# A change to a kernel

A Trainium2 kernel in raw Bass. Each change is traced through the code before it is run; then its result is given, and at the end why.

## The inputs

From the reference program:

~~~python
kernel_name = 'mk_seq_postln_d2_jaxref_r4_e9c903'
~~~

The reference program's inputs, by name, type and shape:

~~~text
L0_attn_x: float32 [8, 512, 256]
L0_attn_Wqkv: float32 [256, 768]
L0_attn_Wproj: float32 [256, 256]
L0_attn_bproj: float32 [256]
L0_attn_alpha: float32 [16]
L0_attn_beta: float32 [16]
L0_attn_gamma: float32 [16]
L0_attn_A: float32 [4, 32, 32]
L0_attn_Wphi1: float32 [4, 32, 16]
L0_attn_bphi1: float32 [4, 16]
L0_attn_Wphi2: float32 [4, 16, 4]
L0_attn_bphi2: float32 [4, 4]
L0_attn_Wpsi1: float32 [4, 32, 32]
L0_attn_bpsi1: float32 [4, 32]
L0_attn_ln_g: float32 [4, 32]
L0_attn_ln_b: float32 [4, 32]
L0_attn_Wpsi2: float32 [4, 32, 4]
L0_attn_bpsi2: float32 [4, 4]
L0_attn_mixing: float32 [4]
L0_attn_temp_scale: float32 []
L0_ffn_slot_query: float32 [1, 16, 256]
L0_ffn_d_Wq: float32 [256, 256]
L0_ffn_d_Wk: float32 [256, 256]
L0_ffn_d_Wv: float32 [256, 256]
L0_ffn_d_Wo: float32 [256, 256]
L0_ffn_d_bq: float32 [256]
L0_ffn_d_bk: float32 [256]
L0_ffn_d_bv: float32 [256]
L0_ffn_d_bo: float32 [256]
L0_ffn_c_Wq: float32 [256, 256]
L0_ffn_c_Wk: float32 [256, 256]
L0_ffn_c_Wv: float32 [256, 256]
L0_ffn_c_Wo: float32 [256, 256]
L0_ffn_c_bq: float32 [256]
L0_ffn_c_bk: float32 [256]
L0_ffn_c_bv: float32 [256]
L0_ffn_c_bo: float32 [256]
L0_ffn_e_ln_g: float32 [16, 256]
L0_ffn_e_ln_b: float32 [16, 256]
L0_ffn_e_W1: float32 [16, 256, 1024]
L0_ffn_e_b1: float32 [16, 1024]
L0_ffn_e_Wg: float32 [16, 256, 1024]
L0_ffn_e_bg: float32 [16, 1024]
L0_ffn_e_W2: float32 [16, 1024, 256]
L0_ffn_e_b2: float32 [16, 256]
L1_attn_Wq: float32 [256, 256]
L1_attn_Wk: float32 [256, 256]
L1_attn_Wv: float32 [256, 256]
L1_attn_Wo: float32 [256, 256]
L1_attn_gn_weight: float32 [256]
L1_attn_gn_bias: float32 [256]
L1_ffn_wqkv: float32 [2, 256, 1536]
L1_ffn_q_scale: float32 [2, 64]
L1_ffn_k_scale: float32 [2, 64]
L1_ffn_wo: float32 [2, 512, 256]
L1_ffn_ln_g: float32 [2, 256]
L1_ffn_ln_b: float32 [2, 256]
L1_ffn_w1: float32 [2, 256, 1364]
L1_ffn_b1: float32 [2, 1364]
L1_ffn_w2: float32 [2, 682, 256]
L1_ffn_b2: float32 [2, 256]
~~~

## The kernel

This version passes the check below. Parts that the changes do not touch are left out, as marked.

~~~python
import concourse.bass as bass
from concourse import mybir
from contextlib import ExitStack
F32 = mybir.dt.float32
BF16 = mybir.dt.bfloat16
ACT = mybir.ActivationFunctionType
ALU = mybir.AluOpType
AX = mybir.AxisListType
P = 128
SEQS, TOKENS, CH = 8, 512, 256
TILES = TOKENS // P
CHUNKS = CH // P
EPS = 1e-5
def split(ap, *sizes):
    names = "abcd"[:len(sizes)]
    return ap.rearrange(f"p ({' '.join(names)}) -> p {' '.join(names)}", **dict(zip(names, sizes)))
# ... lines 17 to 24 left out
        self.e, self.s, self.continues, self.seen = e, s, continues, {}
    def wait_ge(self, sem, value):
        if isinstance(sem, str):
            value += self.continues.get(sem, ("", 0))[1] if value else 0
            sem = self.s[sem]
        if value > self.seen.get(id(sem), 0):
            self.seen[id(sem)] = value
            self.e.wait_ge(sem, value)
class Chain:
    def __init__(self, sem):
        self.sem, self.n = sem, 0
    def up(self):
        self.n += 1
        return self.sem
class Ring:
    def __init__(self, banks, uses, counts):
        self.banks, self.place, self.uses, self.counts = banks, {u: n for n, u in enumerate(uses)}, uses, counts
# ... lines 42 to 47 left out
        kind, unit, index = self.uses[n]
# ... lines 49 to 52 left out
        self.arena, self.at, self.end = arena, at, end
    def take(self, n):
        at = self.at
# ... lines 56 to 58 left out
UNITS, UNIT, HALF, HD1, H1 = 32, 4, 8, 16, 16
STACK, ROWS = 96, 8
LAG = 2
def tasks1():
    at = {(u, t): [] for u in range(-LAG, UNITS) for t in range(TILES)}
    gates = iter(range(9))
    for u in range(-1, 5):
        for t in (1, 3):
            for k in gates:
                at[u, t].append(("gate", 0, k))
                break
    for k in range(SEQS):
        if k + 1 < SEQS:
            for h in (0, 1):
                for side in (0, 1):
                    at[4 * k + 2 * h, side].append(("qk", 2 * k + 2 + h, side))
            for t, step in enumerate(((4 * k + 1, 0), (4 * k + 1, 2), (4 * k + 1, 3), (4 * k + 3, 1))):
# ... lines 76 to 85 stand in the diff
            if k + 1 < SEQS:
                at[4 * k + 4, 0].append(("apply", b, 0))
                at[4 * k + 4, 1].append(("turn0", b, 0))
                at[4 * k + 4, 3].append(("turn1", b, 0))
    for n, step in enumerate(((3, 0), (3, 2), (3, 3))):
        at[step].append(("slot", 0, n))
    return at
GATE_IN, GATE_OUT = (1, 2, 3, 4, 5, 6, 8, 12, 14), (2, 3, 4, 5, 6, 7, 9, 13, 15)
# ... lines 94 to 100 stand in the diff
    def layout1(self):
        nc, r = self.nc, Columns(self.arena, self.R, self.END)
        self.w1qkv = split(r.take(1536), CHUNKS, 3, CH)
        self.whole = [r.take(2 * TOKENS) for _ in range(2)]
        self.parts = [split(r.take(3 * TOKENS // 2).bitcast(BF16), 3, TOKENS) for _ in range(2)]
        self.rows16 = [r.take(TOKENS // 2).bitcast(BF16) for _ in range(2)]
        values = [r.take(TILES * H1 * 32)]
        self.ex = [split(r.take(UNIT * TOKENS), UNIT, TOKENS) for _ in range(3)]
        values.append(r.take(TILES * H1 * 32))
        self.values = [split(v, TILES, H1, 32) for v in values]
        self.stack = [r.take(2 * UNIT * TOKENS // 2) for _ in range(4)]
        self.shift16 = [split(r.take(TILES * ROWS * UNIT // 2).bitcast(BF16), TILES, ROWS, UNIT) for _ in range(4)]
        self.maxima = [r.take(32) for _ in range(2)]
        assert r.at >= self.R + 11296 + 2048 * EARLY2
        self.w1proj = split(r.take(1024), 4, CH)
        setup = r.take(160)
        self.alpha = setup[:, 0:2]
        self.beta16 = split(setup[:, 2:34].bitcast(BF16)[:, 0:48], 3, H1)
        self.brest = split(setup[:, 40:72], 2, H1)
        self.factor = split(r.take(32), 4, SEQS)
        self.sums = [r.take(4 * TOKENS) for _ in range(2)]
# ... lines 122 to 124 left out
        r.at = here
        g = r.take(16 + 9 * P)
        self.wqk = split(r.take(1024), CHUNKS, H1, 2 * HD1)
        self.g_mean = split(g[:, 0:16], CHUNKS, SEQS)
        self.g_flat = g[:, 0:16]
        self.g_area = [g[:, 16 + i * P:16 + (i + 1) * P] for i in range(9)]
        self.meet, self.const = split(r.take(512), CHUNKS, 256), r.take(16)[:, 0:2]
        once = self.sums[1]
        self.slot_w = [split(once[:, at:at + 512], CHUNKS, CH) for at in (0, 512)]
        self.q_blk, self.q_T = split(once[:, 1024:1536], CHUNKS, 16, 16), split(once[:, 1536:1568], CHUNKS, 16)
        self.stacks_dram = nc.dram_tensor("stacks", (2 * SEQS, 2, STACK, HALF * TOKENS), BF16).ap()
        self.shift_dram = nc.dram_tensor("shifts", (UNITS, ROWS * UNIT, TOKENS), BF16).ap()
# ... lines 137 to 152 left out
    def tensor1(self, e, w):
# ... lines 154 to 156 left out
        before = None
        for u, t in self.steps1():
            for j in range(UNIT):
                n = u + LAG
                if n < UNITS:
                    k = (n * TILES + t) * UNIT + j
                    stack = split(self.stack[n % 4].bitcast(BF16), 2, UNIT, TOKENS)
# ... lines 164 to 166 left out
                    e.matmul(self.psum[:, k % 3], stack[0:STACK, 0, j, t * P:(t + 1) * P], stack[0:STACK, 1, j, :],
                             start=True, stop=True).then_inc(s["a_max"], 1)
                if u >= 0:
                    k = (u * TILES + t) * UNIT + j
                    stack = split(self.stack[u % 4].bitcast(BF16), 2, UNIT, TOKENS)
                    w.wait_ge("a_shl%d" % (u % 4), 16 * (u // 4 + 1))
                    if k >= 2:
                        w.wait_ge("a_e", k - 1)
                    e.matmul(self.psum[:, 3 + k % 2], stack[:, 1, j, t * P:(t + 1) * P], stack[:, 0, j, :],
                             start=True, stop=True).then_inc(s["a_exp"], 1)
# ... lines 177 to 184 left out
        for kind, unit, index in TAIL:
# ... lines 186 to 189 left out
    def tensor1_values(self, e, w, u, t):
        s, b, g, k = self.s, u // 4, u % 4, u * TILES + t
        ex, v, bank = self.ex[k % 3], self.values[b % 2], self.psum[:, 5 + u % 2]
        w.wait_ge("a_e", 4 * k + 4)
        w.wait_ge("a_vr", 4 * b + 4)
# ... lines 195 to 198 left out
        i.then_inc(s["a_av"], 1)
    def tensor1_task(self, e, w, kind, unit, index):
        s = self.s
        if kind not in MISC:
# ... lines 203 to 205 left out
        if emptied and emptied[0] == "a_gated":
            w.wait_ge("a_gated", GATE_OUT[emptied[1] - 1])
        elif emptied and emptied[0] == "slot":
            w.wait_ge(("s_blk", "s_met", "s_con")[emptied[1]], 1)
        elif emptied:
            w.wait_ge(*emptied)
        if kind == "qk":
            b, c = divmod(unit, 2)
            w.wait_ge("l_wqkv", 16)
# ... lines 215 to 217 left out
            i.then_inc(s["a_qk"], 1)
        elif kind == "v":
# ... lines 220 to 222 left out
            i.then_inc(s["a_v"], 1)
        elif kind == "shift":
# ... lines 225 to 228 left out
            i.then_inc(s["a_shift"], 1)
        elif kind == "proj":
            sums = self.sums[unit % 2]
            w.wait_ge("a_scale", 4 * unit + 4)
            w.wait_ge("l_wproj", 16)
# ... lines 234 to 236 left out
            i.then_inc(s["a_proj"], 1)
        elif kind == "turn0" or kind == "turn1":
            c = 1 if kind == "turn1" else 0
            w.wait_ge("a_norm", unit + 1)
# ... lines 241 to 245 left out
        elif kind == "slot":
            flat = lambda ap: ap.rearrange("p h s -> p (h s)")
            w.wait_ge("l_slot", 32)
# ... lines 249 to 259 left out
    def tensor1_gate(self, e, w, k, bank):
        s, S = self.s, self.S
        ax, hid, phi, psi, dev, sq, rs, pg, psi2 = self.g_area
        qk = ax
        w.wait_ge("a_gated", GATE_IN[k])
        w.wait_ge("l_small", 16)
        if k == 0:
            w.wait_ge("l_wqk", 16)
# ... lines 268 to 288 left out
        i.then_inc(s["a_gate"], 1)
    def scalar1(self, e, w):
# ... lines 291 to 293 left out
        for u, t in self.steps1():
            if u >= 0:
                ex = self.ex[(u * TILES + t) % 3]
                for j in range(UNIT):
                    k = (u * TILES + t) * UNIT + j
                    w.wait_ge("a_exp", k + 1)
                    if u * TILES + t >= 3:
                        w.wait_ge("a_av", u * TILES + t - 2)
                    e.activation(ex[:, j], self.psum[:, 3 + k % 2], ACT.Exp).then_inc(s["a_e"], 1)
            if t == 1 and 0 <= u + 1 < UNITS:
                n = u + 1
                w.wait_ge("a_shift", n + 1)
                if n >= 2:
                    w.wait_ge("a_sho%d" % (n % 2), 16 * (n // 2))
                e.activation(self.rows16[n % 2][0:ROWS * UNIT], self.psum[0:ROWS * UNIT, 7], ACT.Copy).then_inc(s["a_rows"], 1)
            for task in self.at1[u, t]:
                self.scalar1_task(e, w, *task)
        for kind, unit, index in TAIL:
# ... lines 312 to 315 left out
    def scalar1_task(self, e, w, kind, unit, index):
        s, S, bank = self.s, self.S, self.psum[:, 7]
        if kind == "qk":
            n = 2 * unit + index
            w.wait_ge("a_qk", n + 1)
# ... lines 321 to 325 left out
            if index == 0:
                w.wait_ge("a_setup", 1)
                e.activation(whole, bank, ACT.Copy, scale=self.alpha[:, unit % 2:unit % 2 + 1]).then_inc(s["a_whole"], 1)
            else:
                e.activation(whole, bank, ACT.Copy).then_inc(s["a_whole"], 1)
        elif kind == "v":
            w.wait_ge("a_v", 4 * unit + index + 1)
            w.wait_ge("a_made_p", 2)
            if unit >= 2:
                w.wait_ge("a_av", 16 * (unit - 1))
            e.activation(self.values[unit % 2][:, index, :, 0:HD1], split(bank[:, 0:CH], H1, HD1), ACT.Copy).then_inc(s["a_vr"], 1)
        elif kind == "turn1":
            w.wait_ge("a_put1", unit + 1)
            e.activation(self.xT[:, unit, 1, 1:], bank, ACT.Copy).then_inc(s["a_xTa"], 1)
        elif kind == "slot" and index == 1:
            w.wait_ge("s_mm", 2)
            e.activation(self.meet.rearrange("p a b -> p (a b)"), bank, ACT.Copy).then_inc(s["s_met"], 1)
# ... lines 343 to 348 stand in the diff
                w.wait_ge("a_gate", 2)
                w.wait_ge("l_small", 16)
                e.activation(hid, bank[:, 0:P], ACT.Silu, bias=S("a_bphi1")).then_inc(s["a_gated"], 1)
            elif index == 6:
                w.wait_ge("a_gated", 9)
                e.activation(sq, rs, ACT.Sqrt).then_inc(s["a_gated"], 1)
                w.wait_ge("a_gated", 11)
                e.activation(pg, dev, ACT.Gelu).then_inc(s["a_gated"], 1)
    def vector1(self, e, w):
        s, S = self.s, self.S
        own = self.own1 = Chain(s["a_dve"])
        w.wait_ge("l_keep", 16)
        e.tensor_scalar(self.alpha, S("a_alpha"), HD1 ** -0.5 / 0.72, None, ALU.mult).then_inc(s["a_setup"], 1)
        e.tensor_copy(self.ident16, self.ident).then_inc(own.up(), 1)
# ... lines 363 to 367 left out
        before = None
        for u, t in self.steps1():
            n = u + LAG
            if n < UNITS:
                mx = split(self.maxima[n % 2][:, 0:16], TILES, UNIT)
                for j in range(UNIT):
                    k = (n * TILES + t) * UNIT + j
                    w.wait_ge("a_max", k + 1)
                    e.tensor_reduce(mx[:, t, j:j + 1], self.psum[:, k % 3], AX.X, ALU.max, negate=True).then_inc(s["a_m"], 1)
# ... lines 377 to 381 left out
            if t == TILES - 1 and n < UNITS:
                self.vector1_shift(e, w, n)
        self.vector1_aside(e, w, UNITS - 1)
        for kind, unit, index in TAIL:
# ... lines 386 to 389 left out
    def vector1_setup(self, e, w):
        s, S, own = self.s, self.S, self.own1
        beta, rest = self.beta16, self.brest
        e.tensor_copy(beta[:, 0], S("a_beta")).then_inc(own.up(), 1)
        w.wait_ge(own.sem, own.n)
        e.tensor_tensor(rest[:, 0], S("a_beta"), beta[:, 0], ALU.subtract).then_inc(own.up(), 1)
        w.wait_ge(own.sem, own.n)
        e.tensor_copy(beta[:, 1], rest[:, 0]).then_inc(own.up(), 1)
        w.wait_ge(own.sem, own.n)
# ... lines 399 to 409 stand in the diff
            for n in range(3):
                e.tensor_copy(self.shift16[g][:, :, 2 + n], repeated(beta[:, n, 4 * g:4 * g + 4], TILES)).then_inc(own.up(), 1)
    def vector1_aside(self, e, w, u):
        s, b, g = self.s, u // 4, u % 4
        w.wait_ge("a_av", 4 * u + 4)
        if g == 0 and b >= 2:
            w.wait_ge("a_proj", 4 * (b - 1))
        e.tensor_copy(self.sums[b % 2][:, g * TOKENS:(g + 1) * TOKENS], self.psum[:, 5 + u % 2]).then_inc(s["a_out"], 1)
    def vector1_shift(self, e, w, n):
        s, own, g = self.s, self.own1, n % 4
        mx, rest = (split(self.maxima[n % 2][:, at:at + 16], TILES, UNIT) for at in (0, 16))
        out = self.shift16[g]
        w.wait_ge("a_m", 16 * (n + 1))
        e.tensor_tensor(mx, mx, repeated(self.S("a_beta")[:, 4 * g:4 * g + 4], TILES), ALU.subtract).then_inc(own.up(), 1)
        if n >= 4:
            w.wait_ge("a_shift", n - 3)
        w.wait_ge(own.sem, own.n)
        e.tensor_copy(out[:, :, 0], mx).then_inc(own.up(), 1)
        w.wait_ge(own.sem, own.n)
        e.tensor_tensor(rest, mx, out[:, :, 0], ALU.subtract).then_inc(own.up(), 1)
        w.wait_ge(own.sem, own.n)
        e.tensor_copy(out[:, :, 1], rest).then_inc(s["a_prep"], 1)
    def vector1_task(self, e, w, kind, unit, index):
        s, own, bank = self.s, self.own1, self.psum[:, 7]
        if kind == "qk" and unit < 2:
            self.cut1(e, w, own, s["a_cutv"], unit, index)
        elif kind == "inverse":
            w.wait_ge("a_den_l", 16 * (unit + 1))
            e.reciprocal(self.few, self.few).then_inc(s["a_inv"], 1)
        elif kind == "scale":
            sums = self.sums[unit % 2]
            w.wait_ge("a_inv_l", 64 * (unit + 1))
            w.wait_ge("a_gated", 15)
            for g in (2 * index, 2 * index + 1):
                cols = slice(g * TOKENS, (g + 1) * TOKENS)
                e.scalar_tensor_tensor(sums[:, cols], sums[:, cols], self.factor[:, g, unit:unit + 1], self.dens[:, cols],
                                       ALU.mult, ALU.mult).then_inc(s["a_scale"], 1)
        elif kind == "proj":
            x = self.x_nat[:, unit, index]
            w.wait_ge("a_proj", 4 * unit + index + 1)
            w.wait_ge("a_bias", unit + 1)
            e.tensor_tensor(x, x, bank[:, 0:CH], ALU.add).then_inc(s["a_x"], 1)
        elif kind == "norm":
            self.stats_of(e, w, "a_x", [4 * unit + t + 1 for t in range(TILES)], self.norm1[unit % 2], self.x_nat[:, unit], s["a_stat"])
        elif kind == "apply":
            w.wait_ge("a_rstd", unit + 1)
            self.normalise(e, self.norm1[unit % 2], self.x_nat[:, unit], s["a_norm"])
        elif kind == "turn0":
            w.wait_ge("a_put0", unit + 1)
            e.tensor_copy(self.xT[:, unit, 0, 1:], bank).then_inc(s["a_xTd"], 1)
        elif kind == "gate":
            self.vector1_gate(e, w, index, bank)
        elif kind == "slot" and index == 0:
            head_of = split(self.S("head_of"), CHUNKS, 16)
            w.wait_ge("s_mm", 1)
            for f in range(CHUNKS):
                e.tensor_scalar(self.q_T[:, f], bank[:, f * 16:f * 16 + 16], self.S("d_bq")[:, f:f + 1], 0.25, ALU.add, ALU.mult).then_inc(own.up(), 1)
# ... lines 467 to 470 left out
        elif kind == "slot" and index == 2:
            w.wait_ge("s_mm", 3)
            e.tensor_copy(self.const, bank[:, 0:2]).then_inc(s["s_con"], 1)
    def cut1(self, e, w, own, done, half, side):
        s, n = self.s, 2 * half + side
        whole, left, part = self.whole[n % 2][:, 0:TOKENS], self.whole[n % 2][:, TOKENS:], self.parts[n % 2]
        w.wait_ge("a_whole", n + 1)
        if n >= 2:
            w.wait_ge("a_st%d" % (n % 2), 48 * (n // 2))
        e.tensor_copy(part[:, 0], whole).then_inc(own.up(), 1)
        w.wait_ge(own.sem, own.n)
        e.tensor_tensor(left, whole, part[:, 0], ALU.subtract).then_inc(own.up(), 1)
        w.wait_ge(own.sem, own.n)
        e.tensor_copy(part[:, 1], left).then_inc(own.up(), 1)
        w.wait_ge(own.sem, own.n)
        e.tensor_tensor(part[:, 2], left, part[:, 1], ALU.subtract).then_inc(done, 1)
# ... lines 487 to 500 stand in the diff
            e.tensor_scalar(phi[0:16], bank[0:16, 0:P], S("a_bphi2")[0:16], None, ALU.add).then_inc(gated, 1)
        elif k == 3:
            e.tensor_copy(hid, bank[:, 0:P]).then_inc(gated, 1)
        elif k == 4:
            e.tensor_scalar(psi, bank[:, 0:P], S("a_bpsi1"), None, ALU.add).then_inc(gated, 1)
        elif k == 5:
            e.scalar_tensor_tensor(dev, bank[:, 0:P], -1.0 / 32, psi, ALU.mult, ALU.add).then_inc(gated, 1)
            w.wait_ge(gated, 7)
            e.tensor_tensor(sq, dev, dev, ALU.mult).then_inc(gated, 1)
        elif k == 6:
            e.tensor_scalar(rs, bank[:, 0:P], 1.0 / 32, EPS, ALU.mult, ALU.add).then_inc(gated, 1)
            w.wait_ge(gated, 10)
            e.reciprocal(rs, sq).then_inc(own.up(), 1)
            w.wait_ge(own.sem, own.n)
            e.tensor_tensor(dev, dev, rs, ALU.mult).then_inc(own.up(), 1)
            w.wait_ge(own.sem, own.n)
            e.tensor_scalar(dev, dev, S("a_lng"), S("a_lnb"), ALU.mult, ALU.add).then_inc(gated, 1)
        elif k == 7:
            e.tensor_scalar(psi2[0:16], bank[0:16, 0:P], S("a_bpsi2")[0:16], None, ALU.add).then_inc(gated, 1)
            w.wait_ge(gated, 13)
            e.tensor_tensor(psi2[0:16], psi2[0:16], phi[0:16], ALU.mult).then_inc(own.up(), 1)
            w.wait_ge(own.sem, own.n)
            e.tensor_scalar(psi2[0:16], psi2[0:16], S("a_temp")[0:16], S("a_mix")[0:16], ALU.mult, ALU.mult).then_inc(gated, 1)
        elif k == 8:
            e.scalar_tensor_tensor(self.factor, split(bank[:, 0:32], 4, SEQS), 1.0, spread(S("a_gamma"), [P, 4, SEQS]), ALU.add, ALU.mult).then_inc(gated, 1)
    def gpsimd1(self, e, w):
        s = self.s
        own = self.ownp1 = Chain(s["a_pool"])
        for n in range(2):
# ... lines 530 to 535 stand in the diff
            for task in self.at1[u, t]:
                self.gpsimd1_task(e, w, *task)
        for kind, unit, index in TAIL:
            if kind == "s":
                self.gpsimd2_slot(e, w, unit)
            else:
                self.gpsimd1_task(e, w, kind, unit, index)
    def gpsimd1_task(self, e, w, kind, unit, index):
        s, own = self.s, self.ownp1
        if kind == "qk" and unit >= 2:
            self.cut1(e, w, own, s["a_cutp"], unit, index)
        elif kind == "v" and index == 0:
            w.wait_ge("n%d" % unit, 16)
            w.wait_ge("l_small", 16)
            e.tensor_tensor(self.x_nat[:, unit], self.x_nat[:, unit], repeated(self.S("a_bproj"), TILES), ALU.add).then_inc(s["a_bias"], 1)
        elif kind == "gather":
            rows = self.sums[unit % 2][HD1:P:32]
            w.wait_ge("a_out", 4 * unit + 4)
            w.wait_ge("a_gated", 15)
# ... lines 555 to 560 left out
        elif kind == "inverse":
            w.wait_ge("a_inv", unit + 1)
            e.dma_start(self.dens_dram[unit, 1].rearrange("j t -> (j t)").rearrange("(p n) -> p n", p=P), self.few).then_inc(s["a_inv_s"], 16)
            w.wait_ge("a_inv_s", 16 * (unit + 1))
            for j in range(4):
                e.dma_start(self.dens[32 * j:32 * j + 32], self.dens_dram[unit, 1, j:j + 1].to_broadcast([32, 4 * TOKENS])).then_inc(s["a_inv_l"], 16)
        elif kind == "norm":
            w.wait_ge("a_stat", unit + 1)
# ... lines 569 to 594 stand in the diff
        w.wait_ge("a_st1", 48 * (half + 1))
        if u >= 4:
            w.wait_ge("a_exp", 16 * (u - 3))
        for side in range(2):
            e.dma_start(split(self.stack[u % 4].bitcast(BF16), 2, UNIT * TOKENS)[0:STACK, side],
                        self.stacks_dram[half, side, :, g2 * UNIT * TOKENS:(g2 + 1) * UNIT * TOKENS]).then_inc(s["a_fetch%d" % (u % 4)], 16)
    def sync1_task(self, e, w, kind, unit, index):
        s = self.s
        if kind != "qk":
            return
        n = 2 * unit + index
        if n < 4:
            w.wait_ge("a_cutv", n + 1)
        else:
            w.wait_ge("a_cutp", n - 3)
        part = self.parts[n % 2]
        to = self.stacks_dram[unit, index].rearrange("(n d) (h t) -> n (d h) t", d=HD1, h=HALF)
        if index == 0:
            runs = ((0, part[:, 0:3]), (3, part[:, 0:2]), (5, part[:, 0:1]))
        else:
            runs = ((0, repeated(part[:, 0], 3)), (3, repeated(part[:, 1], 2)), (5, part[:, 2:3]))
        for at, src in runs:
            e.dma_start(to[at:at + src.shape[1]].rearrange("n q t -> q n t"), src).then_inc(s["a_st%d" % index], 16)
# ... lines 618 to 621 left out
TAIL = [("apply", 6, 0), ("gather", 7, 0), ("turn0", 6, 0), ("turn1", 6, 0), ("s", 0, 0), ("s", 1, 0), ("inverse", 7, 0), ("s", 2, 0), ("scale", 7, 0), ("scale", 7, 1),
        ("proj", 7, 0), ("proj", 7, 1), ("s", 3, 0), ("proj", 7, 2), ("proj", 7, 3), ("norm", 7, 0), ("s", 4, 0), ("apply", 7, 0), ("s", 5, 0), ("turn0", 7, 0), ("turn1", 7, 0),
        ("s", 6, 0), ("s", 7, 0), ("s", 8, 0), ("s", 9, 0)]
class Block2:
    SEMS = ["l_slot", "l_dw", "l_cw", "l_eb", "s_mm", "s_blk", "s_met", "s_con", "s_sc", "s_turn", "s_take", "s_add", "s_neg", "s_norm", "s_gath", "s_exp", "s_aT", "s_bias",
            "h_mm", "h_v", "h_p", "h_hT", "h_zero", "q_mm", "q_x", "x_up", "x_act", "x_turn", "x_hidT", "x_down", "x_back", "x_mul", "x_out",
            "k_mm", "k_kv", "c_kb", "c_vb", "c_vo", "c_cp", "c_sc", "c_sub", "c_exp", "c_rden", "c_mul", "c_turn", "c_aT", "c_av", "c_x"]
    SEMS += ["l_e%d" % n for n in range(RING2)]
# ... lines 630 to 664 left out
    def tensor2_slot(self, e, w, n):
        s, ps, a, b, c = self.s, self.psum, n, n - 1, n - 2
        if n == 0:
            w.wait_ge("a_m", 512)
            w.wait_ge("s_met", 1)
            w.wait_ge("s_con", 1)
        for t in range(2):
# ... lines 672 to 679 left out
            if 0 <= b < SEQS:
# ... lines 681 to 683 left out
                else:
                    w.wait_ge("a_e", 512)
# ... lines 686 to 699 left out
        for unit in units:
# ... lines 701 to 834 left out
        unit = 6 + 4 * q + place
# ... lines 836 to 863 left out
        for unit in units:
# ... lines 865 to 919 left out
    def vector2_slot(self, e, w, n):
# ... lines 921 to 940 left out
        if a < SEQS:
            own = self.own1
            for t in range(2):
                w.wait_ge("s_exp", 2 * a + t + 1)
                e.reciprocal(st[:, 8 + t:9 + t], st[:, 4 + t:5 + t]).then_inc(own.up(), 1)
                w.wait_ge(own.sem, own.n)
                e.tensor_scalar(work[:, t], work[:, t], st[:, 8 + t:9 + t], None, ALU.mult).then_inc(s["s_norm"], 1)
    def vector2(self, e, w):
        s, S, ps, own = self.s, self.S, self.psum, self.own1
        o, h, tmp, st = self.o2, self.h2, self.tmp2, self.st2
        w.wait_ge("h_mm", 1)
        e.tensor_tensor(tmp, ps[:, 6, 0:256], S("d_bv"), ALU.add).then_inc(s["h_v"], 1)
        e.tensor_copy(self.chosen[0:EXPERTS], spread(self.ident[0:EXPERTS, 0:EXPERTS], [EXPERTS, EXPERTS, 32])).then_inc(own.up(), 1)
# ... lines 954 to 956 left out
        e.tensor_tensor(o, ps[:, 0, 0:256], S("d_bo"), ALU.add).then_inc(own.up(), 1)
        w.wait_ge(own.sem, own.n)
        e.tensor_tensor(o, o, S("slot"), ALU.add).then_inc(s["h_v"], 1)
        w.wait_ge("h_v", 3)
        e.bn_stats(st[:, 0:6], o).then_inc(own.up(), 1)
# ... lines 962 to 966 left out
        e.tensor_scalar(h, o, st[:, 6:7], st[:, 8:9], ALU.subtract, ALU.mult).then_inc(own.up(), 1)
        w.wait_ge(own.sem, own.n)
        e.tensor_tensor(h, h, S("e_lng"), ALU.mult).then_inc(own.up(), 1)
        w.wait_ge(own.sem, own.n)
        e.tensor_tensor(h, h, S("e_lnb"), ALU.add).then_inc(s["h_v"], 1)
# ... lines 972 to 994 left out
        for n, (bias, scale) in enumerate((("c_bk", 0.25), ("c_bv", 1.0))):
# ... lines 996 to 1004 left out
        for n in range(SEQS + 2):
            a, b, c = n, n - 1, n - 2
            if 0 <= b < SEQS:
                x, den, rden = self.s2[b % 3][:, 0:1024], self.s2[b % 3][:, 1088:1152], self.s2[b % 3][:, 1152:1216]
                w.wait_ge("c_exp", b + 1)
                e.tensor_reduce(den, split(x, 64, SLOTS2), AX.X, ALU.add).then_inc(own.up(), 1)
                w.wait_ge(own.sem, own.n)
                e.reciprocal(rden, den).then_inc(s["c_rden"], 1)
            if a < SEQS:
# ... lines 1014 to 1016 left out
                e.tensor_reduce(split(mx, 4, 16), scores, AX.X, ALU.max).then_inc(own.up(), 1)
# ... lines 1018 to 1021 left out
            if 0 <= c < SEQS:
                for pair in range(2):
# ... lines 1024 to 1026 left out
                    e.tensor_tensor(y, y, split(ps[:, 6 + pair], 2, 256), ALU.add).then_inc(s["c_x"], 1)
# ... lines 1028 to 1031 left out
    def gpsimd2_slot(self, e, w, n):
        c = n - 2
        if c >= 0:
            w.wait_ge("s_take", c + 1)
            e.tensor_tensor(self.x_nat[:, c], self.x_nat[:, c], repeated(self.S("c_bo"), TILES), ALU.add).then_inc(self.s["s_bias"], 1)
    def gpsimd2(self, e, w):
        s, st, own = self.s, self.st2, self.ownp1
        e.memset(self.padded, 0.0).then_inc(s["h_zero"], 1)
        w.wait_ge("h_p", 1)
        e.tensor_scalar(st[:, 9:10], st[:, 7:8], EPS, None, ALU.add).then_inc(s["h_p"], 1)
# ... lines 1042 to 1045 left out
        for n in range(SEQS + 2):
# ... lines 1047 to 1050 left out
            if n >= 1 and n - 1 < SEQS:
# ... lines 1052 to 1055 left out
                e.tensor_scalar(small[:, 40:44], mv[:, :, 0], -1.0, None, ALU.mult).then_inc(own.up(), 1)
# ... lines 1057 to 1066 left out
    def sync2(self, e, w):
        s = self.s
        w.wait_ge("a_av", 4 * UNITS)
        w.wait_ge("a_st0", 48 * 16)
        w.wait_ge("a_st1", 48 * 16)
        for n in ("d_Wv", "d_Wo"):
            e.dma_start(self.W2[n], split(self.dram[n], CHUNKS, CH)).then_inc(s["l_dw"], 16)
        for n in ("c_Wq", "c_Wk", "c_Wv", "c_Wo"):
            e.dma_start(self.W2[n], split(self.dram[n], CHUNKS, CH)).then_inc(s["l_cw"], 16)
# ... lines 1076 to 1082 left out
        for n, name in enumerate(("e_b1", "e_bg")):
            e.dma_start(self.e_bias[n][0:EXPERTS], self.dram[name]).then_inc(s["l_eb"], 16)
# ... lines 1085 to 1091 left out
    def expert2(self, e, o):
        m, x = ORDER2[o]
        e.dma_start(self.ring2[o % RING2], self.dram[m][x]).then_inc(self.s["l_e%d" % (o % RING2)], 16)
H3, HD3 = 8, 32
SLOTS3 = SEQS + 3
class Block3:
    SEMS = ["l_r", "l_decay"]
    CONTINUES = {
# ... lines 1100 to 1106 stand in the diff
        ring = Columns(self.arena, self.ring2_at, self.R + 22336)
        self.wq3, self.wkv3, self.wo3 = split(ring.take(512), CHUNKS, CH), split(ring.take(1024), CHUNKS, 2 * CH), split(ring.take(512), CHUNKS, CH)
        self.decay3 = [split(ring.take(1024), CHUNKS, TOKENS) for _ in range(2)]
        low = Columns(self.arena, self.R, self.R + 8224)
        self.a3 = [split(low.take(4 * TOKENS), 4, TOKENS) for _ in range(2)]
        self.qk3 = [split(r.take(2048), 2, CHUNKS, TOKENS) for r in (ring, low)]
        nat = [r.take(2048) for r in (ring, low)]
        self.kn3, self.vn3 = ([split(n[:, at:at + 1024], TILES, CH) for n in nat] for at in (0, 1024))
# ... lines 1115 to 1125 left out
        self.ring3 = Ring([0, 1], uses, {
            "turn0": ("r_xTb", 1, 1, 1), "turn1": ("r_xTa", 1, 1, 1), "q": ("r_qk", 4, 1, 1), "k": ("r_qk", 4, 3, 1), "st": ("r_mask", 2, 1, 1),
            "nat": ("r_vn", 2, 1, 1), "kt": ("r_kn", 2, 1, 1), "stat": ("r_mean", 2, 1, 1), "wo": ("r_x", 2, 1, 1)})
# ... lines 1129 to 1198 left out
    def tensor3_own(self, e, w, b, g):
        qk = self.qk3[b % 2]
# ... lines 1201 to 1214 left out
    def tensor3_y(self, e, w, b, g):
        qk, vn, a, s3, bank = self.qk3[b % 2], self.vn3[b % 2], self.a3[g], self.state3[g], self.psum[:, 6 + g]
        if b:
            w.wait_ge("r_yn", 2 * (b - 1) + g + 1)
# ... lines 1219 to 1236 left out
    def tensor3_out(self, e, w, b, pair):
        yn = self.yn3[b % 2]
        w.wait_ge("r_yn", 2 * b + 2)
# ... lines 1240 to 1245 left out
    def tensor3_turn(self, e, w, b):
        w.wait_ge("r_norm", b + 1)
# ... lines 1248 to 1255 left out
    def scalar3_slot(self, e, w, n):
        if n >= 3:
            b = n - 3
            w.wait_ge("r_put0", b + 1)
            e.activation(self.xT[:, b, 0, 1:], self.psum[:, self.ring3.bank(("turn0", b, 0))], ACT.Copy).then_inc(self.s["r_xTb"], 1)
            w.wait_ge("r_put1", b + 1)
            e.activation(self.xT[:, b, 1, 1:], self.psum[:, self.ring3.bank(("turn1", b, 0))], ACT.Copy).then_inc(self.s["r_xTa"], 1)
        if n < SEQS:
            if n >= 2:
                w.wait_ge("r_y", 2 * (n - 1))
            for pair in range(2):
                w.wait_ge("r_nat", 2 * n + pair + 1)
                e.activation(self.vn3[n % 2][:, 2 * pair:2 * pair + 2], split(self.psum[:, self.ring3.bank(("nat", n, pair))], 2, CH), ACT.Copy).then_inc(self.s["r_vn"], 1)
            for g in range(2):
                w.wait_ge("r_kt", 2 * n + g + 1)
                e.activation(self.kn3[n % 2][:, :, g * P:(g + 1) * P], split(self.psum[:, self.ring3.bank(("kt", n, g))], TILES, P), ACT.Copy).then_inc(self.s["r_kn"], 1)
# ... lines 1272 to 1324 left out
        own, st = self.own1, self.st3[g]
# ... lines 1326 to 1332 left out
        own, st = self.own1, self.st3[g]
# ... lines 1334 to 1338 left out
        e.tensor_tensor(st[:, 11:12], st[:, 9:10], st[:, 10:11], ALU.subtract).then_inc(self.s["r_var"], 1)
    def vector3_normed(self, e, w, b, g):
        own, st, S = self.own1, self.st3[g], self.S
# ... lines 1342 to 1350 left out
        e.tensor_scalar(self.yn3[b % 2][:, g], self.psum[:, 6 + g], st[:, 14:15], st[:, 16:17], ALU.mult, ALU.add).then_inc(self.s["r_yn"], 1)
# ... lines 1352 to 1364 left out
        own, s3 = self.ownp1, self.state3[g]
# ... lines 1366 to 1370 left out
        own, st = self.ownp1, self.st3[g]
# ... lines 1372 to 1397 left out
    for since, kind, index in PARTS_MLP[(slot - MLP_FIRST) % MLP_STEP][part - 1]:
# ... lines 1399 to 1402 left out
class Block4:
    SEMS = ["m_shifted", "l_wqk4", "l_wv4", "l_wo4", "l_w1", "l_w2", "l_rot", "t_qa", "t_rn", "m_hTa", "m_gelu", "m_half", "m_hp", "m_gate", "m_lin", "m_w2"]
# ... lines 1405 to 1417 left out
        small = Columns(self.arena, self.small_from, self.small_from + 3152)
# ... lines 1419 to 1451 left out
        kind, m, index = self.ring4.uses[place]
# ... lines 1453 to 1577 left out
        for m, kind, index in mlp_pieces(slot, part):
# ... lines 1579 to 1647 left out
        at, pr, rden = 0 if i % TILES else P, split(self.probs[i % 2][:, 0:2048], H4, 2 * P), self.probs[i % 2][:, 2064:2072]
# ... lines 1649 to 1670 left out
        at = 0 if i % TILES else P
# ... lines 1672 to 1679 left out
        at = 0 if i % TILES else 1
# ... lines 1681 to 1685 left out
        s, S = self.s, self.S
        for m, kind, index in mlp_pieces(slot, part):
# ... lines 1688 to 1739 left out
        at = 0 if i % TILES else P
# ... lines 1741 to 1750 left out
        at, rn = 0 if i % TILES else P, self.work4[i % 2][:, 2064:2072]
# ... lines 1752 to 1794 left out
        at = 0 if i % TILES else 1
# ... lines 1796 to 1799 left out
    def vector4_mlp(self, e, w, slot, part):
        s, S, own = self.s, self.S, self.own1
# ... lines 1802 to 1809 left out
        for m, kind, index in mlp_pieces(slot, part):
# ... lines 1811 to 1830 left out
            if kind == "back" and not index:
                w.wait_ge("m_back0", m + 1)
                e.tensor_copy(self.xT[:, b, 0, 1:], bank).then_inc(s["m_yTd"], 1)
            elif kind == "hT" and not index:
                w.wait_ge("m_hp", 2 * m + 1)
                w.wait_ge("l_late", 16)
                e.tensor_scalar(self.hT[:, 0], bank, S(f"l_g{l}")[:, 0:1], S(f"l_b{l}")[:, 0:1], ALU.mult, ALU.add).then_inc(s["m_hTd"], 1)
            elif kind == "lin":
                w.wait_ge("m_lin", 6 * m + LIN_AT[index] + 1)
                w.wait_ge("m_gelu", 6 * m + index + 1)
                e.scalar_tensor_tensor(self.hidden[index], bank[:, 0:self.hidden[index].shape[1]], split(S(f"b_1{l}"), 2, HID_TILES)[:, 0, index:index + 1], self.hidden[index],
                                       ALU.add, ALU.mult).then_inc(s["m_hid"], 1)
    def gpsimd4(self, e, w):
        s, own = self.s, self.ownp1
        self.gpsimd4_rotary(e, w, 0)
        for n in range(SLOTS4):
            if n == TILES4 // 2 - 3:
                self.gpsimd4_rotary(e, w, 1)
            if n < TILES4:
# ... lines 1850 to 1852 left out
                e.tensor_scalar(ss, ss, 1e-24, None, ALU.max).then_inc(own.up(), 1)
# ... lines 1854 to 1858 left out
                for side in range(2):
                    x = work[:, 512 * side:512 * side + 512]
                    w.wait_ge("t_rot", 2 * n + side + 1)
                    e.tensor_tensor(x, x, work[:, 1024 + 512 * side:1536 + 512 * side], ALU.add).then_inc(s["t_qa"], 1)
# ... lines 1863 to 1866 left out
        for at, scales in ((0, rot[:, 1024:1152]), (512, rot[:, 1152:1280])):
            table = split(rot[:, at:at + 512], TILES, 2 * HD4)
            e.tensor_tensor(table, table, repeated(scales, TILES), ALU.mult).then_inc(self.s["t_rotary"], 1)
    def gpsimd4_mlp(self, e, w, slot):
        s = self.s
        for m in range(MLPS):
# ... lines 1873 to 1883 left out
            elif r == 1:
# ... lines 1885 to 1887 left out
                e.tensor_tensor(x, x, repeated(self.S(f"b_2{l}"), TILES), ALU.add).then_inc(s["m_bias"], 1)
# ... lines 1889 to 1891 left out
    def sync4(self, e, w):
# ... lines 1893 to 1902 left out
        for b in range(SEQS):
            w.wait_ge("r_norm", b + 1)
            e.dma_start(self.kept_dram[b], self.x_nat[:, b].rearrange("p t c -> p (t c)")).then_inc(s["x%d" % b], 16)
# ... lines 1906 to 1940 left out
    def store4(self, e, w, b):
        w.wait_ge("f_norm", b + 1)
        e.dma_start(self.out[b].rearrange("(t p) c -> p t c", p=P), self.x_nat[:, b]).then_inc(self.s["x%d" % b], 16)
class Program(Block1, Block2, Block3, Block4):
    SEMS = ["l_keep", "l_small", "l_late", "l_wqkv", "l_wproj", "l_wqk", "edge"] + [n % b for n in ("x%d", "n%d") for b in range(SEQS)]
    COLUMNS = 206 * 256 + 448
    def __init__(self, nc, dram, small_at, out):
        self.nc, self.dram, self.small_at, self.out = nc, dram, small_at, out
    def build(self):
# ... lines 1950 to 1953 left out
        with ExitStack() as ctx:
            self.s = {n: ctx.enter_context(nc.semaphore(n)) for names in (Program.SEMS, *(block.SEMS for block in blocks)) for n in names}
            self.s.update({n: self.s[earlier] for n, (earlier, _) in continues.items()})
            self.arena = ctx.enter_context(nc.sbuf_tensor("arena", [P, self.COLUMNS], F32))
            self.psum = ctx.enter_context(nc.psum_tensor("banks", [P, 8, 512], F32))
# ... lines 1959 to 1966 left out
    def layout(self):
        r = Columns(self.arena, 0, self.COLUMNS)
        self.x_nat = split(r.take(SEQS * TILES * CH), SEQS, TILES, CH)
        self.xT = split(r.take(SEQS * CHUNKS * (TOKENS + 1)), SEQS, CHUNKS, TOKENS + 1)
        self.pieces = {"keep": r.take(self.dram["keep"].shape[-1])}
        self.half, self.ident16 = r.take(64), r.take(64).bitcast(BF16)
        self.small_from = r.at
        self.pieces["small"] = r.take(self.dram["small"].shape[-1])
        self.pieces["late"] = r.take(self.dram["late"].shape[-1])
# ... lines 1976 to 1981 left out
    def S(self, name):
        group, at, n = self.small_at[name]
        return self.pieces[group][:, at:at + n]
    def tensor(self, e, w):
        w.wait_ge("edge", 2)
        self.tensor1(e, w)
        self.tensor2(e, w)
# ... lines 1989 to 1995 stand in the diff
        self.scalar4(e, w)
    def vector(self, e, w):
        self.vector1(e, w)
        self.vector2(e, w)
        self.vector3(e, w)
        self.vector4(e, w)
    def gpsimd(self, e, w):
        e.memset(self.xT[:, :, :, 0:1], 0.0).then_inc(self.s["edge"], 1)
        e.memset(self.half, -0.5).then_inc(self.s["edge"], 1)
        w.wait_ge("edge", 2)
        self.gpsimd1(e, w)
        self.gpsimd2(e, w)
        self.gpsimd3(e, w)
        self.gpsimd4(e, w)
    def sync(self, e, w):
        s, d = self.s, self.dram
        xT = split(d["xT"], SEQS, CHUNKS, TOKENS)
# ... lines 2013 to 2037 stand in the diff
            w.wait_ge(name, values[t])
            e.bn_stats(stats[:, t], x[:, t]).then_inc(own.up(), 1)
        w.wait_ge(own.sem, own.n)
        for t in range(TILES):
            i = e.bn_aggr(mv[:, t], stats[:, t])
        i.then_inc(done, 1)
    def rsqrt(self, e, w, small, done):
        own, mv = self.ownp1, split(small[:, 24:32], TILES, 2)
        e.tensor_scalar(small[:, 36:40], mv[:, :, 1], EPS, None, ALU.add).then_inc(own.up(), 1)
# ... lines 2047 to 2061 left out
def _constants():
# ... lines 2063 to 2069 left out
    out["ones5"] = _padded(np.ones((5, 1), f4), (32, 1)).repeat(1, 1)
    out["ones5"] = np.concatenate([np.zeros((96, 1), f4), out["ones5"]])
    out["head_of"] = np.stack([((c * 128 + p)[:, None] // 16 == np.arange(16)[None, :]) for c in (0, 1)], 1).astype(f4).reshape(128, 32)
# ... lines 2073 to 2099 left out
def _layouts(inp):
    import numpy as np
    I = {k: np.asarray(v) for k, v in inp.items()}
# ... lines 2103 to 2105 left out
    L = {k[7:]: v for k, v in I.items() if k.startswith("L1_ffn_")}
# ... lines 2107 to 2110 left out
    big, small = {}, {}
# ... lines 2112 to 2145 left out
        small[n] = col2(D[n])
    for n in ("d_bv", "d_bo", "c_bo"):
        small[n] = bc(D[n])
# ... lines 2149 to 2162 left out
    for l in range(2):
# ... lines 2164 to 2176 left out
        qk = np.stack([L["q_scale"][l], L["k_scale"][l]])
# ... lines 2178 to 2184 left out
    at, groups = {}, {}
# ... lines 2186 to 2189 left out
        at[n] = (group, sum(q.shape[1] for q in parts), a.shape[1])
# ... lines 2191 to 2194 left out
def kernel(**inputs):
# ... lines 2196 to 2199 left out
    dram = {n: nc.dram_tensor(f"in_{n}", a.shape, mybir.dt.float32, kind="ExternalInput").ap() for n, a in arrays.items()}
# ... lines 2201 to 2204 left out
~~~

## The check

Each version is built for the chip and then run in the instruction-level simulator with its race detector on. The run must end, and the outputs must be finite and agree with the reference within bounds. A version can fail by a data race, a semaphore race, a deadlock, NaN or inf, wrong values, a read of memory that it has not written, or a refusal by the build. The simulator fills memory that was never written with NaN and refuses most reads of bytes that still belong to an earlier tile. The race detector takes semaphore waits and drains, with what follows from them, as order. Queue order serves between TensorE's matmuls and transposes, except in the row-tile case below; on another engine it does not order a compute instruction's write after an earlier compute instruction's read, whatever the distance. It also counts as data races, when nothing orders them, two engines on one PSUM bank and 32-partition quadrant, reads included; two matmuls from different row tiles of one tiling mode into one bank and quadrant; and two Pool instructions in which different Q7 cores both read or both write the same 16 partitions, the cores being counted from each operand's start partition. A wait on an engine's compute instruction covers its earlier compute instructions. Most reads of SBUF or PSUM bytes last written under another tensor's name are refused, padding included.

## Change 1, to the kernel above

~~~diff
--- before.py
+++ after.py
@@ -76,10 +76,10 @@
                 at[step].append(("v", k + 1, t))
         if k:
             b = k - 1
-            at[4 * k, 1].append(("gather", b, 0))
-            at[4 * k, 3].append(("inverse", b, 0))
-            at[4 * k + 1, 2].append(("scale", b, 0))
-            at[4 * k + 1, 3].append(("scale", b, 1))
+            at[4 * k, 0].append(("gather", b, 0))
+            at[4 * k + 1, 1].append(("inverse", b, 0))
+            at[4 * k + 2, 0].append(("scale", b, 0))
+            at[4 * k + 2, 1].append(("scale", b, 1))
             for t, step in enumerate(((4 * k + 2, 3), (4 * k + 3, 0), (4 * k + 3, 2), (4 * k + 3, 3))):
                 at[step].append(("proj", b, t))
             at[4 * k + 3, 3].append(("norm", b, 0))
@@ -94,7 +94,7 @@
 EARLY1 = [("qk", 0, 0), ("qk", 0, 1), ("qk", 1, 0), ("qk", 1, 1), ("v", 0, 0), ("v", 0, 1), ("v", 0, 2), ("v", 0, 3)]
 MISC = ("qk", "v", "shift", "gate", "slot", "proj", "turn0", "turn1")
 class Block1:
-    SEMS = ["a_made_v", "a_made_p", "a_setup", "a_max", "a_exp", "a_av", "a_shift", "a_qk", "a_v", "a_proj", "a_put0", "a_put1", "a_gate", "a_e", "a_whole", "a_vr",
+    SEMS = ["a_made_p", "a_setup", "a_max", "a_exp", "a_av", "a_shift", "a_qk", "a_v", "a_proj", "a_put0", "a_put1", "a_gate", "a_e", "a_whole", "a_vr",
             "a_rows", "a_xTa", "a_m", "a_prep", "a_out", "a_scale", "a_x", "a_xTd", "a_cutv", "a_cutp", "a_gated", "a_inv", "a_stat", "a_rstd", "a_norm", "a_bias",
             "a_dve", "a_pool", "a_st0", "a_st1", "a_fetch0", "a_fetch1", "a_fetch2", "a_fetch3", "a_shl0", "a_shl1", "a_shl2", "a_shl3", "a_sho0", "a_sho1",
             "a_den_s", "a_den_l", "a_inv_s", "a_inv_l"]
@@ -343,6 +343,13 @@
         elif kind == "gate":
             ax, hid, phi, psi, dev, sq, rs, pg, psi2 = self.g_area
             if index == 0:
+                for b in range(SEQS):
+                    w.wait_ge("x%d" % b, 16)
+                    for c in range(CHUNKS):
+                        n = 2 * b + c
+                        spare = self.ex[n // 4][:, n % 4] if n < 12 else split(self.sums[0], 4, TOKENS)[:, n % 4]
+                        i = e.activation(spare, self.xT[:, b, c, 1:], ACT.Copy, scale=1.0 / TOKENS, accum_out=self.g_mean[:, c, b:b + 1])
+                i.then_inc(s["a_gated"], 1)
                 w.wait_ge("a_gate", 1)
                 e.activation(ax[0:32], bank[0:32, 0:P], ACT.Copy).then_inc(s["a_gated"], 1)
             elif index == 1:
@@ -399,11 +406,6 @@
         e.tensor_tensor(rest[:, 1], rest[:, 0], beta[:, 1], ALU.subtract).then_inc(own.up(), 1)
         w.wait_ge(own.sem, own.n)
         e.tensor_copy(beta[:, 2], rest[:, 1]).then_inc(own.up(), 1)
-        for n in range(4):
-            stack = self.stack[n]
-            e.memset(stack[STACK:P, 0:UNIT * TOKENS // 2], 0.0).then_inc(s["a_made_v"], 1)
-            e.tensor_copy(split(stack.bitcast(BF16), 2, UNIT * TOKENS)[STACK:P, 1],
-                          S("ones5")[STACK:P].to_broadcast([P - STACK, UNIT * TOKENS])).then_inc(s["a_made_v"], 1)
         w.wait_ge(own.sem, own.n)
         w.wait_ge("a_made_p", 6)
         for g in range(4):
@@ -487,14 +489,7 @@
     def vector1_gate(self, e, w, k, bank):
         s, S, own, gated = self.s, self.S, self.own1, self.s["a_gated"]
         ax, hid, phi, psi, dev, sq, rs, pg, psi2 = self.g_area
-        if k == 0:
-            for b in range(SEQS):
-                w.wait_ge("x%d" % b, 16)
-                e.tensor_reduce(self.g_mean[:, :, b], self.xT[:, b, :, 1:], AX.X, ALU.add).then_inc(own.up(), 1)
-            w.wait_ge(own.sem, own.n)
-            e.tensor_scalar(self.g_flat, self.g_flat, 1.0 / TOKENS, None, ALU.mult).then_inc(gated, 1)
-            return
-        if k == 1:
+        if k < 2:
             return
         w.wait_ge("a_gate", k + 1)
         if k == 2:
@@ -530,6 +525,14 @@
             e.memset(self.values[n], 1.0).then_inc(s["a_made_p"], 1)
         for g in range(4):
             e.memset(self.shift16[g], 0.0).then_inc(s["a_made_p"], 1)
+        w.wait_ge("l_keep", 16)
+        for n in range(4):
+            stack = self.stack[n]
+            w.wait_ge("a_made_p", 6 + 2 * n)
+            e.memset(stack[STACK:P, 0:UNIT * TOKENS // 2], 0.0).then_inc(s["a_made_p"], 1)
+            w.wait_ge("a_made_p", 7 + 2 * n)
+            e.tensor_copy(split(stack.bitcast(BF16), 2, UNIT * TOKENS)[STACK:P, 1],
+                          self.S("ones5")[STACK:P].to_broadcast([P - STACK, UNIT * TOKENS])).then_inc(s["a_made_p"], 1)
         for task in EARLY1:
             self.gpsimd1_task(e, w, *task)
         for u, t in self.steps1():
@@ -569,26 +572,45 @@
             self.rsqrt(e, w, self.norm1[unit % 2], s["a_rstd"])
     def sync1(self, e, w):
         s, n_before = self.s, 0
-        for unit in range(2):
-            self.sync1_task(e, w, "qk", unit, 0)
-            self.sync1_task(e, w, "qk", unit, 1)
-            self.fetch1(e, w, 2 * unit)
-            self.fetch1(e, w, 2 * unit + 1)
+        self.load1(e, "x", 1, 2, 3)
+        self.sync1_task(e, w, "qk", 0, 0)
+        self.sync1_task(e, w, "qk", 0, 1)
+        self.load1(e, "x", 4, 5)
+        self.fetch1(e, w, 0)
+        self.fetch1(e, w, 1)
+        self.sync1_task(e, w, "qk", 1, 0)
+        self.sync1_task(e, w, "qk", 1, 1)
+        self.load1(e, "x", 6, 7)
+        e.dma_start(self.wqk, split(self.dram["a_wqk"], CHUNKS, H1, 2 * HD1)).then_inc(s["l_wqk"], 16)
+        self.fetch1(e, w, 2)
+        self.fetch1(e, w, 3)
+        self.load1(e, "n", 0)
+        e.dma_start(self.w1proj, split(self.dram["a_wproj"], 4, CH)).then_inc(s["l_wproj"], 16)
+        self.load1(e, "n", 1, 2, 3, 4, 5, 6, 7)
+        for n, name in enumerate(("d_Wq", "d_WkT")):
+            e.dma_start(self.slot_w[n], split(self.dram[name], CHUNKS, CH)).then_inc(s["l_slot"], 16)
         for u, t in self.steps1():
+            if t == 0 and u >= 1 and u + 3 < UNITS:
+                self.fetch1(e, w, u + 3)
             if t == 1 and 0 <= u + 1 < UNITS:
                 n = u + 1
                 w.wait_ge("a_rows", n + 1)
                 e.dma_start(self.shift_dram[n], self.rows16[n % 2][0:ROWS * UNIT]).then_inc(s["a_sho%d" % (n % 2)], 16)
                 w.wait_ge("a_sho%d" % (n % 2), 16 * (n // 2 + 1))
-                w.wait_ge("a_made_v", 8)
+                w.wait_ge("a_made_p", 14)
                 if n >= 4:
                     w.wait_ge("a_exp", 16 * (n - 3))
                 e.dma_start(split(self.stack[n % 4].bitcast(BF16), 2, UNIT * TOKENS)[STACK:STACK + ROWS, 0],
                             self.shift_dram[n].rearrange("(s j) t -> s (j t)", j=UNIT)).then_inc(s["a_shl%d" % (n % 4)], 16)
             for task in self.at1[u, t]:
                 self.sync1_task(e, w, *task)
-            if t == 1 and u >= 1 and u + 3 < UNITS:
-                self.fetch1(e, w, u + 3)
+    def load1(self, e, kind, *sequences):
+        xT = split(self.dram["xT"], SEQS, CHUNKS, TOKENS)
+        for b in sequences:
+            if kind == "x":
+                e.dma_start(self.xT[:, b, :, 1:], xT[:, b]).then_inc(self.s["x%d" % b], 16)
+            else:
+                e.dma_start(self.x_nat[:, b], self.dram["x"][b].rearrange("(t p) c -> p t c", p=P)).then_inc(self.s["n%d" % b], 16)
     def fetch1(self, e, w, u):
         s, (half, g2) = self.s, divmod(u, 2)
         w.wait_ge("a_st0", 48 * (half + 1))
@@ -1100,7 +1122,7 @@
         "r_pq": ("a_qk", 32), "r_nat": ("a_v", 32), "r_kt": ("a_exp", 512), "r_st": ("a_shift", 32), "r_own": ("a_av", 128), "r_y": ("a_max", 512), "r_stat": ("a_gate", 9),
         "r_wo": ("a_proj", 32), "r_put0": ("a_put0", 16), "r_put1": ("a_put1", 16),
         "r_qk": ("a_m", 512), "r_mask": ("a_out", 32), "r_a": ("a_scale", 32), "r_sq": ("a_cutv", 4), "r_mean": ("a_inv", 8),
-        "r_var": ("a_setup", 1), "r_yn": ("a_made_v", 8), "r_x": ("a_x", 32), "r_sn": ("a_stat", 16), "r_norm": ("a_norm", 8),
+        "r_var": ("a_setup", 1), "r_yn": ("s_con", 1), "r_x": ("a_x", 32), "r_sn": ("a_stat", 16), "r_norm": ("a_norm", 8),
         "r_vn": ("a_vr", 32), "r_kn": ("q_x", 16), "r_xTa": ("a_xTa", 16), "r_xTb": ("a_whole", 40),
         "r_cum": ("a_cutp", 28), "r_rs": ("a_bias", 8), "r_rstd": ("a_rstd", 16)}
     def layout3(self):
@@ -1989,7 +2011,6 @@
         self.tensor3(e, w)
         self.tensor4(e, w)
     def scalar(self, e, w):
-        self.loads(e, w)
         self.scalar1(e, w)
         self.scalar2(e, w)
         self.scalar3(e, w)
@@ -2013,25 +2034,12 @@
         e.dma_start(self.xT[:, 0, :, 1:], xT[:, 0]).then_inc(s["x0"], 16)
         e.dma_start(self.w1qkv, split(d["a_wqkv"], CHUNKS, 3, CH)).then_inc(s["l_wqkv"], 16)
         e.dma_start(self.pieces["keep"], d["keep"]).then_inc(s["l_keep"], 16)
+        e.dma_start(self.pieces["small"], d["small"]).then_inc(s["l_small"], 16)
         self.sync1(e, w)
         e.dma_start(self.pieces["late"], d["late"]).then_inc(s["l_late"], 16)
         self.sync2(e, w)
         self.sync3(e, w)
         self.sync4(e, w)
-    def loads(self, e, w):
-        s, d = self.s, self.dram
-        xT = split(d["xT"], SEQS, CHUNKS, TOKENS)
-        w.wait_ge("l_wqkv", 16)
-        e.dma_start(self.pieces["small"], d["small"]).then_inc(s["l_small"], 16)
-        for b in range(1, SEQS):
-            e.dma_start(self.xT[:, b, :, 1:], xT[:, b]).then_inc(s["x%d" % b], 16)
-        e.dma_start(self.wqk, split(d["a_wqk"], CHUNKS, H1, 2 * HD1)).then_inc(s["l_wqk"], 16)
-        for b in range(SEQS):
-            e.dma_start(self.x_nat[:, b], d["x"][b].rearrange("(t p) c -> p t c", p=P)).then_inc(s["n%d" % b], 16)
-            if b == 0:
-                e.dma_start(self.w1proj, split(d["a_wproj"], 4, CH)).then_inc(s["l_wproj"], 16)
-        for n, name in enumerate(("d_Wq", "d_WkT")):
-            e.dma_start(self.slot_w[n], split(d[name], CHUNKS, CH)).then_inc(s["l_slot"], 16)
     def stats_of(self, e, w, name, values, small, x, done):
         stats, mv, own = split(small[:, 0:24], TILES, 6), split(small[:, 24:32], TILES, 2), self.own1
         for t in range(TILES):
~~~

### Trace

1. Hunks in order.
- H1: "gather" moves to (4k,0), "inverse" to (4k+1,1), "scale" to (4k+2,0) and (4k+2,1).
- H2: semaphore `a_made_v` is dropped.
- H3: ScalarE gate 0 gains 16 Copy activations reading `xT`, writing `spare` (`ex[0..2]`, `sums[0]`) with `accum_out` into `g_mean`; waits `x0..x7`; one `a_gated` increment.
- H4, H6: the fill of `stack[n][96:128]` moves from VectorE to Pool, on `a_made_p`.
- H5: the VectorE mean over `xT` is removed.
- H7: the loads are interleaved in `sync1`; `fetch1(u+3)` moves from t==1 to t==0; the shift load waits `a_made_p` 14.
- H8: `r_yn` continues `s_con` at 1.
- H9, H10: `loads` is removed; the `small` load moves to the sync queue.

2. H3, placement and counts. `tasks1` puts gate 0 at (-1,1), gate 1 at (-1,3), gate 8 at (3,1). `a_gated` keeps its total: count 1 came from VectorE, now from ScalarE's last activation. TensorE gate 0 waits `GATE_IN[0]` = 1, which covers all 16 writes of `g_mean`, a wait on an engine's instruction covering its earlier ones. The scale 1/512 is applied before the accumulator adds, so each `g_mean[:, c, b]` is a mean if the accumulator starts at zero; the Trainium skill does not say how it starts.

3. H3, `spare`. n=0..3 go to `ex[0]`, 4..7 to `ex[1]`, 8..11 to `ex[2]`, 12..15 to `sums[0]` columns 0..2047. All are distinct and [128, 512], matching `xT[:, b, c, 1:]`. Are the next writers ordered? The first Exp, k=0, writes `ex[0][:, 0]` after `a_exp` 1. That matmul at (0,0) follows TensorE's gate 1 at (-1,3), which waited `a_gated` 2, so the order holds. `vector1_aside(0)` writes `sums[0]` after `a_av` 4, later on TensorE still. Both close on `w.wait_ge("a_gated", GATE_IN[k])`.

4. H3 and H7, can the `x` waits be met? `x4`, `x5` follow sync's waits on `a_cutv` 1 and 2, and `x6`, `x7` follow `a_cutv` 4. These cuts need `a_whole` 1..4 from ScalarE's EARLY1 tasks, ahead of (-1,1), and no later load. `fetch1(0..3)` needs only `a_st` 48 and 96. The place of `vector1_setup` is left out; its printed wait `a_made_p` 6 needs only Pool's six memsets, which come ahead of Pool's wait for `l_keep`. No cycle forms.

5. H6, `a_made_p` by hand. Two `values` memsets give 2, four `shift16` memsets give 6. n=0: wait 6, memset to 7, wait 7, copy to 8. n=3: wait 12, memset to 13, wait 13, copy to 14. Sync's wait for 14 is the total. The waits at 2 and 6 name fixed instructions of one in-order producer. Consecutive Pool instructions on the same 16 partitions are separated by a wait each time. The memset covers fp32 columns 0..1023, which is bf16 side 0; the copy fills side 1. Operands are SBUF and start at partition 96, legal for Pool. `ones5` was read before with only `l_keep` printed in `vector1`, consistent with the new `l_keep` wait; the grouping lines are left out. The exp matmul reading rows 96..127 waits `a_shl`, whose DMA follows `a_made_p` 14, so the rows are written first.

6. H7, loads before Pool's first task. Pool's ("v",0,0) waits `n0` and `l_small`. `n0` is issued after `fetch1(3)`, which depends on VectorE cuts only (`n < 4` uses `a_cutv`). All loads are present: small, x1..7, wqk, n0..7, wproj, two slot weights (32). Each has its own semaphore.

7. H7, `fetch1` at t==0, question: does it wait for a store that sync issues later? `fetch1(u+3)` has half=(u+3)//2 and waits `a_st0`, `a_st1` ≥ 48(half+1) and `a_exp` ≥ 16u. Stores: k=0 puts qk unit 2 at (0,0),(0,1) and unit 3 at (2,0),(2,1); unit m sits at u=2m−4. u=1: half 2, stored at (0,·), already issued. u=2: half 2. u=3: half 3, stored at (2,·). u=28: half 15, stored at (26,·). All precede the fetch.
`a_exp` ≥ 16u: for u=1, TensorE must finish (0,3), needing `a_shl0` (sync (-1,1)), max matmuls of unit 2 (fetched in the prologue) and, at (0,1), a shift whose ScalarE copy waits only `a_shift` 2. Slot (u+3)%4 is that of unit u−1, whose exp and max reads are covered by 16u. Its first reader is at (u+1,0). No race or cycle.

8. H1, "gather" b at (4b+4,0) waits `a_out` 4b+4, from `vector1_aside(4b+3)`, after `a_av` 16b+16. The line that places `aside` is left out; the trailing `vector1_aside(UNITS-1)` and `before` show it lagging into step 4b+4 or so. Pool blocks at gather, so does VectorE or TensorE need a later Pool task first? The order in `at[4k,0]` is apply(b−1), qk(2k+2,0), gather: the first cut precedes it. The cut for (4k,1) now follows gather. It delays sync's store at (4k,1), whose shift load at (4k,1) is issued before the task. TensorE needs nothing from sync beyond that until (4k+1,0), whose `a_shl` is that same load. ScalarE's qk copy at (4k,1) waits for an older cut of the same buffer parity. TensorE therefore reaches the values of (4k−1,3) unhindered. For b=0, `a_gated` 15 comes from gate 8 at (3,1), earlier than (4,0).

9. H1, "inverse" at (4k+1,1): VectorE waits `a_den_l` 16(b+1) from gather, earlier; Pool waits `a_inv`. "scale" at (4k+2,0),(4k+2,1) waits `a_inv_l` 64(b+1), issued by Pool at (4k+1,1). Before it Pool runs the cut of (4k,1) and "v" index 0 at (4k+1,0), none needing the scale. "proj" at (4k+2,3) waits `a_scale` 4b+4, still after. Is `dens` for b+1 overwritten before scale b reads it? The `dens` load follows `a_inv` b+2, a VectorE reciprocal at (4k+5,1) queued after scale b, which covers it. `sums[b%2]` reuse waits `a_proj`, unchanged. `few` reuse: Pool waits `a_inv_s` before the next gather; the gather body is left out. TAIL gather 7 and inverse 7 keep their order after unit 6.

10. H8. `s_con` receives one increment (slot index 2), so base 1 is right; `r_yn` increments come from VectorE, the same engine. Question: are the waits on `s_con` 1 ordered before block 3's increments? Both are on TensorE (`emptied` slot 2, `tensor2_slot` 0), the second elided by `seen`; VectorE's `r_yn` increment reads PSUM bank 6+g after later TensorE work. Closed.

11. Removed waits. VectorE loses `x0..x7`. Its later write `self.xT[:, unit, 0, 1:]` in "turn0" waits `a_put0`, a TensorE instruction after gate 0's `a_gated` 1. That orders it after both the loads and ScalarE's new reads of `xT`; "turn1" likewise through `a_put1`. TensorE's own `x` waits for "qk" are left out, but units ≥2 come at (0,0), after `a_gated` 1, which follows all `x` waits. ScalarE loses `l_wqkv`; its first work waits `a_qk`. Gate 0's `ax` write follows `a_gate` 1. The `wqk` load has `l_wqk` at its reader. Whether `arena` regions for new writes alias earlier data: `ex`, `sums[0]` have no earlier user in block 1.

12. Weighing. No certain fault appears. The riskiest new access is ScalarE's scratch write to `ex` and `sums[0]`, closed by `w.wait_ge("a_gated", GATE_IN[k])` through `a_exp` and `a_av`. Residual risks are the accumulator's start value and a cycle through left-out lines. The forecast is a pass.

Verdict before the run: it passes the check (chance of passing: 77 in 100).

### Result

The version failed with a data race.

~~~text
RaceCondition: Serialization hazard (Pool instruction with Q7 core 0 reading SBUF partitions 96-111 then Pool instruction with Q7 core 6 reading SBUF partitions 96-111): the earlier instruction is Pool instruction #20 and engine Pool is only synchronized with Pool instructions through #19 when the current instruction issues; two Q7 cores both reading, or both writing, the same 16 SBUF partitions at the same time can corrupt data and hang the Pool engine (seen on trn2 hardware). Make the Pool engine wait for the earlier instruction's completion before it issues the current one.
Earlier instruction:
I-23168 :  PL TensorCopy wait:S[a_made_p]>=13 out=[dt.bfloat16@arena_set+10298688:[[106368, 32], [1, 2048]]] in=[dt.float32@arena_set+5122210:[[53184, 32], [0, 2048]]]  update:S[a_made_p]++1
Current instruction:
I-23171 :  PL TensorTensor wait:S[l_small]>=16 out=[dt.float32@arena_set:[[53184, 128], [1, 1024]]] in=[dt.float32@arena_set:[[53184, 128], [1, 1024]], dt.float32@arena_set+16692:[[53184, 128], [0, 4], [1, 256]]] op=AluOpType.add  update:S[a_bias]++1
~~~

## Trying a fix

The message pairs two Pool instructions that read SBUF partitions 96-111. The earlier one, #20, is the fourth `tensor_copy` of `self.S("ones5")[STACK:P]`, with its wait `a_made_p` 13. The current one is the add of `a_bproj` to `self.x_nat[:, unit]` in `gpsimd1_task`. The copy starts at partition 96, so core 0 serves 96-111; the add starts at 0, so core 6 does. The fill loop in `gpsimd1` waits before each of its own instructions, but nothing waits for the last copy, which makes the count 14. The add waits only `n0` and `l_small`, so Pool is synchronized through #19, the memset. The change set this off by moving the fill to Pool. Pool needs its own wait for 14 before any task; directly after the loop it covers every later task. No other printed Pool compute instruction starts off partition 0.

~~~diff
--- before.py
+++ after.py
@@ -534,4 +534,5 @@
             e.tensor_copy(split(stack.bitcast(BF16), 2, UNIT * TOKENS)[STACK:P, 1],
                           self.S("ones5")[STACK:P].to_broadcast([P - STACK, UNIT * TOKENS])).then_inc(s["a_made_p"], 1)
+        w.wait_ge("a_made_p", 14)
         for task in EARLY1:
             self.gpsimd1_task(e, w, *task)
~~~

Six memsets and four pairs give exactly 14, all from Pool before the new wait, so it can be met and every fill is complete before the add. `seen` holds 13 there, so the wait is emitted. No count or space changes. The copy depends only on `l_keep`, loaded early, so no cycle is added. What remains is a fault the first one hid, in the scratch writes, the accumulated means or the moved gather and its left-out lines. Chance of passing: 82 in 100.

The patched version passed the check.

The run confirms that Pool's wait for 14 clears the reported pair and that no further fault shows in the check; the patched version was not run on a chip. It cures the fault and gives up only the overlap of the last copy with Pool's first task. "nothing waits for the last copy" is false: `sync1` waits for 14, but Pool did not. The fill's memsets of `stack[STACK:P]` also start off partition 0.

## Why change 1 failed

Two Pool instructions in which different Q7 cores both read, or both write, the same 16 partitions need a wait or an explicit drain between them, even on different bytes. The check's statement gives this rule, and the Trainium skill, "GPSIMD Engine Reference", confirms that consecutive Pool instructions are no barrier between cores. Before the change VectorE did this fill, so Pool had no such pair.

The trace in hindsight. Step 5 went wrong: "Consecutive Pool instructions on the same 16 partitions are separated by a wait each time." It checked this inside `for n in range(4)` only and assumed it at the loop's exit. "Sync's wait for 14 is the total" settled the count for sync, and the trace never asked whether Pool itself waits for 14.

Step 6 reached the other half of the pair, "Pool's ("v",0,0) waits `n0` and `l_small`", and tested it for deadlock alone. Both are DMA semaphores and order nothing against the copy. `kind == "qk" and unit >= 2` skips the four "qk" tasks of EARLY1, so that add is the first instruction after the loop. The step's "Each has its own semaphore" is also false: the two slot weights share `l_slot`. That does no harm, since the printed reader waits for 32, the total of both.

In step 8, "the first cut precedes it" holds only where k + 1 < SEQS; step (28,0) has a gather and no cut.

Step 12's "No certain fault appears" is therefore false: the fault lay in printed lines, and neither the riskiest access it names nor its residual risks include the Pool pair.

To carry over. When instructions whose operands start at a partition other than 0 move onto Pool, check the Pool neighbours on both sides of the new block, including the first instruction after the loop ends. Cores are counted from each operand's start partition. Where different cores would both read, or both write, the same 16 partitions, Pool must wait for the earlier instruction's completion before it issues the later one.
